# A change to a kernel

A Trainium2 kernel in Tile for eight cores. Each change is traced through the code before it is run; then its result is given, and at the end why.

## The kernel

This version passes the check below. Parts that the changes do not touch are left out, as marked.

~~~python
import numpy as np
import ml_dtypes
from concourse import bass, mybir
from concourse.libnrt import ArmIdentity
from concourse.kernels.custom_comms.operand import get_peer_info
F32 = mybir.dt.float32
BF = mybir.dt.bfloat16
FH = mybir.dt.float16
ALU = mybir.AluOpType
ACT = mybir.ActivationFunctionType
AX = mybir.AxisListType
PSUM = bass.MemoryType.PSUM
ENG = mybir.EngineType
H, HD, D, T, NB, E, F = 16, 64, 128, 128, 2, 8, 512
EPS = 1e-5
TEMP = 0.9
SC2 = float(D**-0.5)
def input_shard_spec():
    ax = ("core_a", "core_b", "hbm")
    return {"x": (ax, None, None), "ctx_1024": (ax, None, None)}
def _constants():
    bf = ml_dtypes.bfloat16
    half = HD // 2
    inv = 1.0 / 10000.0 ** (np.arange(0, HD, 2, dtype=np.float32) / HD)
    tok = np.concatenate([np.arange(0, T, 2), np.arange(1, T, 2)])
    ang = tok.astype(np.float32)[:, None] * inv[None, :]
    cos = np.tile(np.cos(ang).T, (4, 1))
    sin = np.tile(np.sin(ang).T, (4, 1))
# ... lines 29 to 33 left out
    row0[0, :] = 1.0
    cs = np.concatenate([cos, sin], axis=1).astype(np.float16)
    sr = np.concatenate([row0, sel.reshape(128, 512)], axis=1).astype(bf)
    mask = (np.triu(np.ones((T, T), np.float32), k=1) * np.float32(-1e10)).astype(np.float32)[tok]
    return cs, sr, mask
PLAN = """
tabe:A a0st:V a0mv:V a1st:V a1mv:V a0l:A a0r:A xn0:V wp0:V warm15:P xt0:P xnT0:V ps:pq000:P wp1:V ps:pq010:P
a1l:A a1r:A raw000:A xn1:V xt1:P xnT1:V m300:V m000:V ps:pq011:P raw010:A m301:V m001:G ps:pq001:P raw011:A
ps:pq101:P raw101:A m101:V ps:pv11:P m201:V rot010:V raw001:A rot011:G ps:pq110:P raw110:A ps:pq111:P m011:G
ps:pq100:P raw100:A m100:V m200:V raw111:A ps:pv01:P m310:G ps:pv00:P m110:V v00:A m010:V v01:A rot001:V
rot000:V v11:A m111:V m211:V m210:V m311:G rot101:G rot110:V warm13:P S0:P nm01:V w1p5:G rot100:V nm03:V
rot111:V nm02:V nm00:V ps:pv10:P warm15:P S1:P warm1:P nt0:P v10:A nm11:V cx0st:V nm10:V nmT0:A warm1:P ST0:P
pt01:A cx0mv:V cc0:G nm13:V nm12:V warm2:P ct0:P pt00:A ps:op01:P ctxT0:V pt02:A pt03:A nt1:P nmT1:V w1p6:G
ps:op00:P ST1:P rs00:V rs01:V ps:op02:P cx1st:V osb00:V ps:ot00:P osb01:V ps:op03:P rs02:V osb02:V pt12:A
ot00:A pa0:P rs03:V osb03:V pt10:A ps:ot01:P ps:ot02:P pb00:P ot01:A ot02:V pt13:A ps:ot03:P ot03:V w1p1:G
ps:op10:P rs10:V osb10:V pt11:A pb01:P pb02:P pb03:P ps:op11:P qT0:A cx1mv:V w1p0:G gwf:G b0st:V w1p7:G rs11:V
b0mv:V b0l:A s20:P osb11:V b0r:A ps:op13:P ps:op12:P ns0:V ps:ot10:P rs12:V ot10:A ps:ot11:P pa1:P nb0:V
pb10:P cc1:G xp0:A osb12:V ot11:A w1p3:G rs13:V w1p2:G ps:ot12:P pT0:P osb13:V ct1:P ps:ot13:P pTs0:A o20:P
rq0:V w1p4:G ot12:A ot13:A x10:V pb11:P y0:V ctxT1:A c0mv:V c0l:V pb12:P c0r:G pb13:P b1st:V qT1:V tabg:A
b1mv:V warm3:P s21:P b1l:V x2p0:V warm1:P xpt0:P b1r:G x20:A ns1:V xf0:P nb1:V x2T0:A ps:hp01:P xfs0:V tz1:A
tu1:V tr1:V hT01:A ps:hp00:P lg0:P l0:V ps:hp03:P xp1:V ps:hp05:P ps:hp04:P hT00:A m80:V hT03:A pT1:P
ps:hp07:P ps:hp06:P gn0:V pTs1:V o21:P x11:V rq1:V ps:hp02:P y1:V th0:A hT05:A fy00:P hT04:A hT02:A c1mv:V
fy03:P hT07:A fy05:P tg0:V c1l:V fy01:P c1r:G g0:V acc00:V fy02:P fy07:P x2p1:V acc01:V xpt1:P hT06:A x21:A
x2b0:G acc02:V acc03:V fy04:P acc04:V xf1:P x2T1:A xfs1:A fy06:P acc05:V ps:hp10:P hT10:A lg1:P l1:V m81:V
ps:hp11:P hT11:A acc06:V ps:hp12:P gn1:V ps:hp13:P ps:hp14:P acc07:V x2b1:G d0st:V th1:A hT13:A tg1:V hT12:A
d0mv:V g1:V d0l:V d0r:G ps:hp16:P fy10:P acc10:V hT14:A t10:V fy11:P acc11:V ps:hp15:P t20:V fy12:P acc12:V
e0st:V fy13:P fy14:P ps:hp17:P hT15:A fy15:P acc13:V hT16:A e0mv:V acc14:V hT17:A fy16:P acc15:V fy17:P
acc16:V e0l:V e0r:G acc17:V tabe2:A d1st:V d1mv:V d1l:A res0:V d1r:A t11:V t21:V e1st:V e1mv:V e1l:A e1r:A
res1:V
"""
class Graph:
    def __init__(self):
        self.ops = {}
        self.cur = None
    def op(self, name, eng, fn, r=(), w=(), alloc=()):
        self.ops[name] = (tuple(eng), fn)
    def ready(self, name, t):
        pass
TANH_EXP = (False, True)
POOL_C = (True, True)
def build(g, env):
    nc, sbt, pst, C = env["nc"], env["sbt"], env["pst"], env["cn"]
    op = g.op
    V1 = lambda d: {"V": d}
    A1 = lambda d: {"A": d}
    P1 = lambda d: {"P": d}
    G1 = lambda d: {"G": d}
    VA = lambda v, a: {"V": v, "A": a}
    VG = lambda v, p: {"V": v, "G": p}
    def copy(e, out, in_):
        if e is nc.scalar:
            e.copy(out, in_)
        else:
            e.tensor_copy(out, in_)
    for name, t in dict(
        x=2.38, gcol=3.6, wq0=3.5, wq1=4.3, cs=4.5, wq2=5.3, sr=5.8, ctx=6.2, wout=7.7, rowsb=7.7, mask=8.3, w1r0=11.6, w1r1=14.8,
        gate=14.9, b2=15.0, w20=16.5, w21=18.1, lngb=18.4, gready=2.2,
    ).items():
        g.ready(name, t)
    def stats(key, src, reads):
        def f1(e):
            e.bn_stats(sbt(key + "st", [128, 6], F32)[:], src())
        def f2(e):
            e.bn_aggr(sbt(key + "mv", [128, 2], F32)[:], sbt(key + "st", [128, 6], F32)[:])
        op(key + "st", V1(0.2), f1, r=reads, w=[key + "st"])
        op(key + "mv", V1(0.075), f2, r=[key + "st"], w=[key + "mv"])
    def mv(key, i):
        return sbt(key + "mv", [128, 2], F32)[:, i : i + 1]
    def col(name):
        return sbt(name, [128, 1], F32)
    def rstd(key, pool, tab):
        if pool:
            op(key + "l", V1(0.075), lambda e: e.tensor_scalar(col(key + "l")[:], mv(key, 1), EPS, None, ALU.add), r=[key + "mv"], w=[key + "l"])
            op(
                key + "r", G1(0.51), lambda e: e.tensor_tensor(col(key + "r")[:], col(key + "l")[:], C["mhalf"][:], ALU.pow),
                r=[key + "l"], w=[key + "r"],
            )
        else:
            op(
                key + "l", A1(0.19), lambda e: e.activation(col(key + "l")[:], mv(key, 1), ACT.Ln, bias=C["epst"][:, 0:1]),
                r=[key + "mv"] + tab, w=[key + "l"],
            )
            op(
                key + "r", A1(0.095), lambda e: e.activation(col(key + "r")[:], col(key + "l")[:], ACT.Exp, scale=-0.5),
                r=[key + "l"] + tab, w=[key + "r"],
            )
# ... lines 120 to 122 left out
    MM = 0.07
    def wpt(i):
        return sbt(f"wp{i}", [128, 2, 16, 32], BF)
    for i in range(2):
        def fw(e, i=i):
            copy(e, wpt(i)[:], C["wqkv"][i][:].rearrange("p (h t f) -> p t h f", t=2, f=32))
        op(f"wp{i}", V1(0.335), fw, r=[f"wq{i}"], w=[f"wp{i}"])
    for b in range(NB):
        g.cur = b
# ... lines 132 to 134 left out
        def fxn(e, b=b, k=k):
            e.tensor_scalar(sbt(f"xn{b}", [128, D], FH)[:], C["x_sb"][:, b, :], mv(k, 0), col(k + "r")[:, 0:1], ALU.subtract, ALU.mult)
        op(f"xn{b}", V1(0.22), fxn, r=[k + "mv", k + "r"], w=[f"xn{b}"])
        def fxt(e, b=b):
            e.matmul(pst(f"ps:xt{b}", [128, T], F32)[:], lhsT=sbt(f"xn{b}", [128, D], FH)[:], rhs=C["permh"][:], start=True, stop=True)
        op(f"xt{b}", P1(MM), fxt, r=[f"xn{b}"], w=[f"ps:xt{b}"], alloc=[f"ps:xt{b}"])
        def fxe(e, b=b):
            e.tensor_scalar(
                sbt(f"xnT{b}", [128, T], FH)[:], pst(f"ps:xt{b}", None, None)[:], C["gcol"][:, 0:1], C["gcol"][:, 1:2], ALU.mult, ALU.add
            )
        op(f"xnT{b}", V1(0.25), fxe, r=[f"ps:xt{b}", "gcol"], w=[f"xnT{b}"])
        for i in range(2):
            for t in range(2):
                pq = f"ps:pq{b}{i}{t}"
                def fq(e, b=b, i=i, t=t, pq=pq):
                    for c in range(4):
                        e.matmul(
                            pst(pq, [128, 4, T], F32)[:, c], lhsT=wpt(i)[:, t, 4 * c : 4 * c + 4, :].rearrange("p h f -> p (h f)"),
                            rhs=sbt(f"xnT{b}", None, None)[:], start=True, stop=True, skip_group_check=True,
                        )
# ... lines 155 to 161 left out
            def tt(name, a, bb, o, b=b, i=i):
                def f(e):
                    def g_(n):
                        if n in ("cos", "sin"):
                            return C[n].unsqueeze(1).broadcast_to(sh)
                        return sbt(n, sh, FH)[:]
                    e.tensor_tensor(sbt(name, sh, FH)[:], g_(a), g_(bb), o)
                op(name, VG(0.335, 1.11), f, r=["cs" if n in ("cos", "sin") else n for n in (a, bb)], w=[name])
            n = f"{b}{i}"
            tt("m0" + n, "raw" + n + "0", "cos", ALU.mult)
            tt("m3" + n, "raw" + n + "0", "sin", ALU.mult)
            tt("m1" + n, "raw" + n + "1", "sin", ALU.mult)
            tt("m2" + n, "raw" + n + "1", "cos", ALU.mult)
            tt("rot" + n + "0", "m0" + n, "m1" + n, ALU.subtract)
            tt("rot" + n + "1", "m2" + n, "m3" + n, ALU.add)
        for i in range(2):
            pv = f"ps:pv{b}{i}"
            def fv(e, b=b, i=i, pv=pv):
                e.matmul(
                    pst(pv, [128, 8, HD], F32)[:], lhsT=sbt(f"xnT{b}", None, None)[:], rhs=C["wqkv"][2][:, 512 * i : 512 * i + 512],
                    start=True, stop=True,
                )
            op(pv, P1(4 * MM), fv, r=[f"xnT{b}", "wq2"], w=[pv], alloc=[pv])
            op(
                f"v{b}{i}", VA(0.6, 0.478),
                lambda e, b=b, i=i, pv=pv: copy(e, C["vsb"][b][:, 8 * i : 8 * i + 8, 0:HD], pst(pv, None, None)[:]),
                r=[pv, "gready"], w=[f"v{b}{i}"],
            )
        k = f"cx{b}"
        stats(k, lambda b=b: C["ctx_sb"][:, b, 0:D], ["ctx"])
        def fcc(e, b=b, k=k):
            e.tensor_scalar(C["cc"][b][:, 0:D], C["ctx_sb"][:, b, 0:D], mv(k, 0), None, ALU.subtract)
        op(f"cc{b}", VG(0.16, 0.3), fcc, r=[k + "mv"], w=[f"cc{b}"])
        op(
            f"ct{b}", P1(MM), lambda e, b=b: e.transpose(pst(f"ps:ct{b}", [128, T], FH)[:], C["cc"][b][:, 0:D], C["identh"][:]),
            r=[f"cc{b}"], w=[f"ps:ct{b}"], alloc=[f"ps:ct{b}"],
        )
        op(
            f"ctxT{b}", VA(0.2, 0.16), lambda e, b=b: copy(e, sbt(f"ctxT{b}", [128, T], FH)[:], pst(f"ps:ct{b}", None, None)[:]),
            r=[f"ps:ct{b}"], w=[f"ctxT{b}"],
        )
        rots = [f"rot{b}{i}{t}" for i in range(2) for t in range(2)]
        def rot(i, t, r, c, b=b):
            return sbt(f"rot{b}{i}{t}", None, None)[r, c, :]
        def fs(e, b=b, rot=rot):
            for c in range(4):
                for t in range(2):
                    for j in range(4):
                        r = slice(32 * j, 32 * j + 32)
                        e.matmul(
                            pst(f"ps:sp{b}{j}", [128, 4, T], F32)[:, c, :], lhsT=rot(0, t, r, c), rhs=rot(1, t, r, c),
                            start=(t == 0), stop=(t == 1), skip_group_check=True,
                        )
        sps = [f"ps:sp{b}{j}" for j in range(4)]
        op(f"S{b}", P1(8 * MM + 0.1), fs, r=rots, w=sps, alloc=sps)
        for j in range(4):
            op(
                f"nm{b}{j}", V1(0.6),
                lambda e, b=b, j=j: e.tensor_reduce(C["nm"][b][:, j, 0:4], pst(f"ps:sp{b}{j}", None, None)[:], AX.X, ALU.max, negate=True),
                r=[sps[j], "gready"], w=[f"nm{b}{j}"],
            )
        op(
            f"nt{b}", P1(0.1),
            lambda e, b=b: e.transpose(pst(f"ps:nt{b}", [128, T], BF)[:], C["nm"][b][:].rearrange("p j c -> p (j c)"), C["identb"][:]),
            r=[f"nm{b}{j}" for j in range(4)], w=[f"ps:nt{b}"], alloc=[f"ps:nt{b}"],
        )
        op(
            f"nmT{b}", VA(0.2, 0.16), lambda e, b=b: copy(e, sbt(f"nmT{b}", [128, T], BF)[:], pst(f"ps:nt{b}", None, None)[:]),
            r=[f"ps:nt{b}"], w=[f"nmT{b}"],
        )
        sts = [f"ps:st{b}{j}" for j in range(4)]
        def fst(e, b=b, rot=rot, sts=sts):
            for c in range(4):
                for t in range(3):
                    for j in range(4):
                        r = slice(32 * j, 32 * j + 32)
                        if t < 2:
                            lh, rh = rot(1, t, r, c), rot(0, t, r, c)
                        else:
                            lh, rh = C["sel"][r, c, :], sbt(f"nmT{b}", None, None)[r, :]
                        e.matmul(
                            pst(sts[j], [128, 4, T], F32)[:, c, :], lhsT=lh, rhs=rh, start=(t == 0), stop=(t == 2), skip_group_check=True
                        )
        op(f"ST{b}", P1(12 * MM + 0.1), fst, r=rots + ["sr", f"nmT{b}"], w=sts, alloc=sts)
        for j in range(4):
            op(
                f"pt{b}{j}", A1(0.478),
                lambda e, b=b, j=j, sts=sts: e.activation(
                    sbt(f"pt{b}{j}", [128, 4, T], FH)[:], pst(sts[j], None, None)[:], ACT.Exp, scale=HD**-0.5
                ),
                r=[sts[j], "tabe"], w=[f"pt{b}{j}"],
            )
            exp_ops.append(f"pt{b}{j}")
        aa = f"ps:aa{b}"
        def fpa(e, b=b, aa=aa):
            a = pst(aa, [128, 2, D], F32)
            xb = C["x_sb"][:, b, :]
            e.matmul(a[:, 0], lhsT=C["bout"], rhs=C["row0"], start=True, stop=False, skip_group_check=True)
            e.matmul(a[:, 0], lhsT=xb, rhs=C["permb"][:], start=False, stop=False, skip_group_check=True)
            e.matmul(a[:, 1], lhsT=C["row0"], rhs=C["bout"], start=False, stop=False, skip_group_check=True)
            e.matmul(a[:, 1], lhsT=C["permb"][:], rhs=xb, start=False, stop=False, skip_group_check=True)
        for j in range(4):
            o_ = f"ps:op{b}{j}"
            def fav(e, b=b, j=j, o_=o_):
                for c in range(4):
                    e.matmul(
                        pst(o_, [128, 4, HD + 1], F32)[:, c, :], lhsT=sbt(f"pt{b}{j}", None, None)[:, c, :], rhs=C["vsb"][b][:, 4 * c + j, :],
                        start=True, stop=True, skip_group_check=True,
                    )
            op(o_, P1(0.16), fav, r=[f"pt{b}{j}", f"v{b}0", f"v{b}1"], w=[o_], alloc=[o_])
            op(
                f"rs{b}{j}", V1(0.09), lambda e, b=b, j=j, o_=o_: e.reciprocal(sbt(f"rs{b}{j}", [128, 4], F32)[:], pst(o_, None, None)[:, :, HD]),
                r=[o_], w=[f"rs{b}{j}"],
            )
            def fn_(e, b=b, j=j, o_=o_):
                if e is nc.scalar:
                    for c in range(4):
                        e.activation(
                            sbt(f"osb{b}{j}", [128, 4, HD], FH)[:, c, :], pst(o_, None, None)[:, c, 0:HD], ACT.Copy,
                            scale=sbt(f"rs{b}{j}", None, None)[:, c : c + 1],
                        )
                    return
                e.tensor_tensor(
                    sbt(f"osb{b}{j}", [128, 4, HD], FH)[:], pst(o_, None, None)[:, :, 0:HD],
                    sbt(f"rs{b}{j}", None, None)[:].unsqueeze(2).broadcast_to([128, 4, HD]), ALU.mult,
                )
            op(f"osb{b}{j}", VA(0.335, 0.82), fn_, r=[o_, f"rs{b}{j}"], w=[f"osb{b}{j}"])
            ot_ = f"ps:ot{b}{j}"
            def fot(e, b=b, j=j, ot_=ot_):
                for i in range(2):
                    e.transpose(
                        pst(ot_, [128, 2, T], FH)[:, i, :], sbt(f"osb{b}{j}", None, None)[:, 2 * i : 2 * i + 2, :].rearrange("p h d -> p (h d)"),
                        C["identh"][:],
                    )
            op(ot_, P1(2 * MM), fot, r=[f"osb{b}{j}"], w=[ot_], alloc=[ot_])
            op(
                f"ot{b}{j}", VA(0.33, 0.264), lambda e, b=b, j=j, ot_=ot_: copy(e, sbt(f"ot{b}{j}", [128, 2, T], FH)[:], pst(ot_, None, None)[:]),
                r=[ot_], w=[f"ot{b}{j}"],
            )
            if j == 0:
                op(f"pa{b}", P1(4 * MM), fpa, r=["x", "rowsb", "sr", f"osb{b}0"], w=[aa], alloc=[aa])
            def fpb(e, b=b, j=j, aa=aa):
                a = pst(aa, None, None)
                for i in range(2):
                    last = j == 3 and i == 1
                    w_, o2_ = C["wout"][:, j, i, :], sbt(f"ot{b}{j}", None, None)[:, i, :]
                    e.matmul(a[:, 0], lhsT=w_, rhs=o2_, start=False, stop=last, skip_group_check=True)
                    e.matmul(a[:, 1], lhsT=o2_, rhs=w_, start=False, stop=last, skip_group_check=True)
            op(f"pb{b}{j}", P1(4 * MM), fpb, r=[f"ot{b}{j}", "wout"], w=[aa])
        op(
            f"qT{b}", VA(0.2, 0.16), lambda e, b=b, aa=aa: copy(e, sbt(f"qT{b}", [128, T], FH)[:], pst(aa, None, None)[:, 0]),
            r=[aa], w=[f"qT{b}"],
        )
        k = f"b{b}"
        stats(k, lambda aa=aa: pst(aa, None, None)[:, 1], [aa])
        tanh = TANH_EXP[b]
        rstd(k, tanh, ["tabe"])
        if not tanh:
            exp_ops += [k + "l", k + "r"]
        op(
            f"s2{b}", P1(MM),
            lambda e, b=b: e.matmul(
                pst(f"ps:s2{b}", [128, T], F32)[:], lhsT=sbt(f"qT{b}", None, None)[:], rhs=sbt(f"ctxT{b}", None, None)[:], start=True, stop=True
            ),
            r=[f"qT{b}", f"ctxT{b}"], w=[f"ps:s2{b}"], alloc=[f"ps:s2{b}"],
        )
        sc2 = SC2 * (0.5 if tanh else 1.0)
        op(
            f"ns{b}", V1(0.22),
            lambda e, b=b, sc2=sc2: e.tensor_tensor_reduce(
                sbt(f"ns{b}", [128, T], F32)[:], pst(f"ps:s2{b}", None, None)[:], C["maskt"][:], sc2, -3.0e38, ALU.add, ALU.max, col(f"mx{b}")[:]
            ),
            r=[f"ps:s2{b}", "mask"], w=[f"ns{b}"],
        )
        op(
            f"nb{b}", V1(0.13), lambda e, b=b, k=k: e.tensor_scalar(col(f"nb{b}")[:], col(f"mx{b}")[:], col(k + "r")[:, 0:1], -1.0, ALU.mult, ALU.mult),
            r=[f"ns{b}", k + "r"], w=[f"nb{b}"],
        )
        if tanh:
            f32t = lambda n, b=b: sbt(f"{n}{b}", [128, T], F32)[:]
            op(
                f"tz{b}", A1(0.39),
                lambda e, b=b, k=k, f32t=f32t: e.activation(f32t("tz"), f32t("ns"), ACT.Tanh, scale=col(k + "r")[:, 0:1], bias=col(f"nb{b}")[:, 0:1]),
                r=[f"nb{b}", f"ns{b}"], w=[f"tz{b}"],
            )
            gelu_ops.append(f"tz{b}")
            tanh_ops.append(f"tz{b}")
            op(f"tu{b}", V1(0.14), lambda e, f32t=f32t: e.tensor_scalar(f32t("tu"), f32t("tz"), -1.0, 1.0, ALU.mult, ALU.add), r=[f"tz{b}"], w=[f"tu{b}"])
            op(f"tr{b}", V1(0.2), lambda e, f32t=f32t: e.reciprocal(f32t("tr"), f32t("tu")), r=[f"tu{b}"], w=[f"tr{b}"])
            op(
                f"xp{b}", V1(0.2),
                lambda e, b=b, f32t=f32t: e.scalar_tensor_tensor(sbt(f"pb{b}", [128, T], FH)[:], f32t("tz"), 1.0, f32t("tr"), ALU.add, ALU.mult),
                r=[f"tr{b}", f"tz{b}"], w=[f"xp{b}"],
            )
        else:
            op(
                f"xp{b}", A1(0.48),
                lambda e, b=b, k=k: e.activation(
                    sbt(f"pb{b}", [128, T], FH)[:], sbt(f"ns{b}", None, None)[:], ACT.Exp, scale=col(k + "r")[:, 0:1], bias=col(f"nb{b}")[:, 0:1],
                    accum_out=col(f"rsum{b}")[:],
                ),
                r=[f"nb{b}", f"ns{b}", "tabe"], w=[f"xp{b}"],
            )
            exp_ops.append(f"xp{b}")
            op(f"rq{b}", V1(0.08), lambda e, b=b: e.reciprocal(col(f"rq{b}")[:], col(f"rsum{b}")[:]), r=[f"xp{b}"], w=[f"rq{b}"])
        op(
            f"x1{b}", V1(0.32),
            lambda e, b=b, k=k, aa=aa: e.tensor_scalar(
                sbt(f"x1{b}", [128, D], F32)[:], pst(aa, None, None)[:, 1], mv(k, 0), col(k + "r")[:, 0:1], ALU.subtract, ALU.mult
            ),
            r=[aa, k + "mv", k + "r"], w=[f"x1{b}"],
        )
        op(
            f"pT{b}", P1(MM), lambda e, b=b: e.transpose(pst(f"ps:pT{b}", [128, T], FH)[:], sbt(f"pb{b}", None, None)[:], C["identh"][:]),
            r=[f"xp{b}"], w=[f"ps:pT{b}"], alloc=[f"ps:pT{b}"],
        )
        op(
            f"pTs{b}", VA(0.2, 0.16), lambda e, b=b: copy(e, sbt(f"pTs{b}", [128, T], FH)[:], pst(f"ps:pT{b}", None, None)[:]),
            r=[f"ps:pT{b}"], w=[f"pTs{b}"],
        )
        op(
            f"o2{b}", P1(MM),
            lambda e, b=b: e.matmul(
                pst(f"ps:o2{b}", [128, D + 1], F32)[:], lhsT=sbt(f"pTs{b}", None, None)[:], rhs=C["cc"][b][:], start=True, stop=True
            ),
            r=[f"pTs{b}", f"cc{b}", "gready"], w=[f"ps:o2{b}"], alloc=[f"ps:o2{b}"],
        )
        if tanh:
            op(f"rq{b}", V1(0.08), lambda e, b=b: e.reciprocal(col(f"rq{b}")[:], pst(f"ps:o2{b}", None, None)[:, D : D + 1]), r=[f"ps:o2{b}"], w=[f"rq{b}"])
        op(
            f"y{b}", V1(0.26),
            lambda e, b=b: e.scalar_tensor_tensor(
                sbt(f"y{b}", [128, D], F32)[:], pst(f"ps:o2{b}", None, None)[:, 0:D], col(f"rq{b}")[:, 0:1], sbt(f"x1{b}", None, None)[:], ALU.mult, ALU.add
            ),
            r=[f"ps:o2{b}", f"rq{b}", f"x1{b}"], w=[f"y{b}"],
        )
        k = f"c{b}"
        op(
            k + "mv", V1(0.2),
            lambda e, b=b, k=k: e.tensor_tensor_reduce(
                sbt(f"yy{b}", [128, D], F32)[:], sbt(f"y{b}", None, None)[:], sbt(f"y{b}", None, None)[:], 1.0 / D, 0.0, ALU.mult, ALU.add,
                sbt(k + "mv", [128, 2], F32)[:, 1:2],
            ),
            r=[f"y{b}"], w=[k + "mv"],
        )
        rstd(k, POOL_C[b], ["tabe"])
        if not POOL_C[b]:
            exp_ops += [k + "l", k + "r"]
        def scaled(e, out, in_, r_):
            if e is nc.scalar:
                e.activation(out, in_, ACT.Copy, scale=r_)
            else:
                e.tensor_scalar(out, in_, r_, None, ALU.mult)
        op(
            f"x2p{b}", V1(0.2), lambda e, b=b, k=k: scaled(e, C["x2p"][b][:, 1:D], sbt(f"y{b}", None, None)[:, 1:D], col(k + "r")[:, 0:1]),
# ... lines 417 to 471 left out
    g.cur = None
# ... lines 473 to 480 left out
        g.cur = b
        for e_ in range(E):
            hp, yg = f"ps:hp{b}{e_}", f"ps:yg{b}{e_}"
            def fh(e, b=b, e_=e_, hp=hp):
                for c in range(4):
                    e.matmul(
                        pst(hp, [128, 4, T], F32)[:, c], lhsT=sbt("w1p%d" % e_, None, None)[:].rearrange("p (f c) -> p c f", c=4)[:, c, :],
                        rhs=sbt(f"x2T{b}", None, None)[:], start=True, stop=True, skip_group_check=True,
                    )
# ... lines 490 to 496 left out
            def fy(e, b=b, e_=e_, yg=yg):
                y_ = pst(yg, [128, D], F32)
                e.matmul(y_[:], lhsT=C["row0"], rhs=C["b2r"][:, D * e_ : D * e_ + D], start=True, stop=False, skip_group_check=True)
                for c in range(4):
                    e.matmul(
                        y_[:], lhsT=sbt(f"hT{b}{e_}", None, None)[:, c, :], rhs=C["w2"][:, e_, c, :], start=False, stop=(c == 3),
                        skip_group_check=True,
                    )
            op(f"fy{b}{e_}", P1(5 * MM), fy, r=[f"hT{b}{e_}", f"w2{e_ // 4}", "b2", "sr"], w=[yg], alloc=[yg])
            def fc(e, b=b, q=e_, yg=yg):
                yy = pst(yg, None, None)[:]
                ga = sbt(f"g{b}", None, None)[:, q : q + 1]
                a = sbt(f"acc{b}{q}", [128, D], F32)[:]
                if q == 0:
                    e.tensor_scalar(a, yy, ga, None, ALU.mult)
                else:
                    e.scalar_tensor_tensor(a, yy, ga, sbt(f"acc{b}{q - 1}", None, None)[:], ALU.mult, ALU.add)
            op(f"acc{b}{e_}", V1(0.26), fc, r=[yg, f"g{b}"] + ([f"acc{b}{e_ - 1}"] if e_ else []), w=[f"acc{b}{e_}"])
    g.cur = None
    op("tabe2", A1(1.28), lambda e: e.preload_act_table_set("natural_log_exp_and_others"), r=gelu_ops, w=["tabe2"])
    for b in range(NB):
        g.cur = b
# ... lines 519 to 543 left out
def kernel(tc, ins, outs):
    ins = {k: v[:] for k, v in ins.items()}
    nc = tc.nc
    out = outs[0][:]
    V, S, G, P, Q = nc.vector, nc.scalar, nc.gpsimd, nc.tensor, nc.sync
# ... lines 549 to 553 left out
    with tc.sbuf_pool(name="sb", bufs=1) as sb, tc.tile_pool(
        name="ps", bufs=1, space=PSUM
    ) as ps, tc.sbuf_pool(name="wk", bufs=2) as wk, tc.manual_schedule():
        wz = sb.tile([128, 384], FH, name="wz")
        V.memset(wz[:], 0.0)
        S.preload_act_table_set("natural_log_exp_and_others")
        x_sb = sb.tile([128, NB, D], BF, name="x_sb")
        Q.dma_start(out=x_sb[:], in_=ins["x"].rearrange("b t d -> t b d"))
        gcol = sb.tile([128, 2], BF, name="gcol")
        S.dma_start(out=gcol[:, 0:1], in_=ins["L0_attn_ln_gamma"].unsqueeze(1))
        S.dma_start(out=gcol[:, 1:2], in_=ins["L0_attn_ln_beta"].unsqueeze(1))
        wqkv = [sb.tile([128, 1024], BF, name=f"wqkv{i}") for i in range(3)]
# ... lines 566 to 568 left out
        csn = sb.tile([128, 256], FH, name="csn")
        S.dma_start(out=csn[:], in_=cs_d[:])
        cos, sin = csn[:, 0:128], csn[:, 128:256]
        Q.dma_start(out=wqkv[2][:], in_=wq_d[:, 2048:3072])
        sr = sb.tile([128, 640], BF, name="sr")
# ... lines 574 to 576 left out
        ctx_sb = sb.tile([128, NB, D], BF, name="ctx_sb")
        Q.dma_start(out=ctx_sb[:], in_=ins["ctx_1024"].rearrange("b t d -> t b d"))
        identf = sb.tile([128, 128], F32, name="identf")
# ... lines 580 to 583 left out
        epst = sb.tile([128, 1], F32, name="epst")
        V.memset(epst[:], EPS)
        mhalf = sb.tile([128, 1], F32, name="mhalf")
        V.memset(mhalf[:], -0.5)
        identh = sb.tile([128, 128], FH, name="identh")
        V.tensor_copy(identh[:], identf[:])
        identb = sb.tile([128, 128], BF, name="identb")
        V.tensor_copy(identb[:], identf[:])
        permh = sb.tile([128, 2, 64], FH, name="permh")
        V.tensor_copy(permh[:], identh[:].rearrange("t (p s) -> t s p", s=2))
        permb = sb.tile([128, 2, 64], BF, name="permb")
# ... lines 595 to 597 left out
        rows = sb.tile([128, 128 + E * D], BF, name="rows")
        G.memset(rows[:], 0.0)
        bout, b2r = rows[:, 0:128], rows[:, 128 : 128 + E * D]
        nm = [sb.tile([128, 4, 32], BF, name=f"nm{b}") for b in range(NB)]
        vsb = [sb.tile([128, H, HD + 1], FH, name=f"vsb{b}") for b in range(NB)]
        x2p = [sb.tile([128, D], FH, name=f"x2p{b}") for b in range(NB)]
        cc_t = [sb.tile([128, D + 1], FH, name=f"cc{b}") for b in range(NB)]
# ... lines 605 to 610 left out
        w1r = sb.tile([128, E, F], BF, name="w1r")
        wout = sb.tile([128, 4, 2, D], BF, name="wout")
        wo = ins["L0_attn_w_out"].rearrange("(i u j p) d -> u p j i d", i=2, u=2, j=4)
        w1 = sb.tile([128, E, F], BF, name="w1")
        w2 = sb.tile([128, E, 4, D], BF, name="w2")
        gw = sb.tile([128, E], BF, name="gw")
        bc = sb.tile([128, 264], BF, name="bc")
        maskt = sb.tile([128, 128], F32, name="maskt")
# ... lines 619 to 641 left out
        CN = dict(
            x_sb=x_sb, gcol=gcol, wqkv=wqkv, cos=cos, sin=sin, row0=row0, sel=sel, ctx_sb=ctx_sb, identf=identf, identh=identh,
            identb=identb, epst=epst, mhalf=mhalf, bout=bout, b2r=b2r, nm=nm, vsb=vsb, x2p=x2p, w1=w1, w1r=w1r, w2=w2, gw=gw,
            gb=gb, lng=lng, lnb=lnb, maskt=maskt, wout=wout, cc=cc_t, permh=permh, permb=permb,
        )
        gath = sb.tile([128, 8, 2 * D], BF, name="gath")
        ov = out.rearrange("(r b) (p s) d -> (b p) r (s d)", b=NB, s=2)
        oo = out.rearrange("(r b) (p s) d -> r b s p d", b=NB, s=2)
        def send(cc, b, res):
            recv = cc.sems[b]
            hs = slice(64 * b, 64 * b + 64)
            for arm in tc.SwitchCoreId([ENG.Pool, ENG.SP]):
                rank = arm.logical % 8
                chip = int(arm) - int(arm) % 8
                rank_of = {ArmIdentity(chip + k, n=512).logical % 8: ArmIdentity(chip + k, n=512) for k in range(8)}
                root = rank_of[0]
                if rank:
                    info = get_peer_info(arm.pa, root.pa)
                    for s_ in range(2):
                        cc.remote_dma(
                            gath[hs, rank, D * s_ : D * s_ + D], res[64 * s_ : 64 * s_ + 64], remote_sem=recv, pid=root.pa.pnc,
                            routing_id=root.pa.rid, dma_engine_mask=info.peer_dma_mask,
                        )
                else:
                    for s_ in range(2):
                        Q.dma_start(out=oo[0, b, s_], in_=res[64 * s_ : 64 * s_ + 64])
                    if b == 0:
                        cc.wait_entry_barrier(synchronizes=[gath[:]])
                    tot = 2 * sum(bin(get_peer_info(rank_of[k].pa, root.pa).peer_dma_mask).count("1") for k in range(1, 8))
                    cc.wait_inc(recv, tot, acquire=[gath[hs]])
                    G.dma_start(out=ov[hs, 1:8], in_=gath[hs, 1:8])
        V_, A_, P_, G_ = "V", "A", "P", "G"
        g = Graph()
        T_ = {}
        def sbt(name, shape, dt):
            if name not in T_:
                T_[name] = sb.tile(shape, dt, name=name)
            return T_[name]
        def pst(name, shape, dt):
            if name not in T_:
                T_[name] = ps.tile(shape, dt, name=name, tag="r", bufs=7)
            return T_[name]
        build(g, dict(nc=nc, sbt=sbt, pst=pst, cn=CN))
        plan = [p.split(":") if p.count(":") == 1 else p.rsplit(":", 1) for p in PLAN.split()]
        HS = {V_: V, A_: S, G_: G, P_: P}
        assert sorted(n for n, _ in plan if not n.startswith("warm")) == sorted(g.ops)
        wps = ps.tile([128, 256], F32, name="wps", tag="w", bufs=1)
        def issue(n, e):
            if n.startswith("warm"):
                for _ in range(int(n[4:])):
                    P.matmul(wps[:], lhsT=wz[:, 0:128], rhs=wz[:, 128:384], start=True, stop=True, skip_group_check=True)
                return
            engs, fn = g.ops[n]
            assert e in engs
            fn(HS[e])
        k = [n for n, _ in plan].index("res0") + 1
        for n, e in plan[:k]:
            issue(n, e)
        with tc.collective(replica_groups=[list(range(8))], shared_outs=[gath[:]], sems=2) as cc:
            send(cc, 0, T_["res0"])
            for n, e in plan[k:]:
                issue(n, e)
            send(cc, 1, T_["res1"])
~~~

## The check

Each version is built for the chip and then run in the instruction-level simulator with its race detector on. The run must end, and the outputs must be finite and agree with the reference within bounds. A version can fail by a data race, a semaphore race, a deadlock, NaN or inf, wrong values, a read of memory that it has not written, or a refusal by the build. The simulator fills memory that was never written with NaN and refuses most reads of bytes that still belong to an earlier tile. Tile gives a tile its slot at its first write; tiles of one tag take their slots in the order in which the code first writes them, while other ready work may be reordered; a deadlock over slots is found when the kernel is built.

## Change 1, to the kernel above

~~~diff
--- before.py
+++ after.py
@@ -37,41 +37,41 @@
     mask = (np.triu(np.ones((T, T), np.float32), k=1) * np.float32(-1e10)).astype(np.float32)[tok]
     return cs, sr, mask
 PLAN = """
-tabe:A a0st:V a0mv:V a1st:V a1mv:V a0l:A a0r:A xn0:V wp0:V warm15:P xt0:P xnT0:V ps:pq000:P wp1:V ps:pq010:P
-a1l:A a1r:A raw000:A xn1:V xt1:P xnT1:V m300:V m000:V ps:pq011:P raw010:A m301:V m001:G ps:pq001:P raw011:A
-ps:pq101:P raw101:A m101:V ps:pv11:P m201:V rot010:V raw001:A rot011:G ps:pq110:P raw110:A ps:pq111:P m011:G
-ps:pq100:P raw100:A m100:V m200:V raw111:A ps:pv01:P m310:G ps:pv00:P m110:V v00:A m010:V v01:A rot001:V
-rot000:V v11:A m111:V m211:V m210:V m311:G rot101:G rot110:V warm13:P S0:P nm01:V w1p5:G rot100:V nm03:V
-rot111:V nm02:V nm00:V ps:pv10:P warm15:P S1:P warm1:P nt0:P v10:A nm11:V cx0st:V nm10:V nmT0:A warm1:P ST0:P
-pt01:A cx0mv:V cc0:G nm13:V nm12:V warm2:P ct0:P pt00:A ps:op01:P ctxT0:V pt02:A pt03:A nt1:P nmT1:V w1p6:G
-ps:op00:P ST1:P rs00:V rs01:V ps:op02:P cx1st:V osb00:V ps:ot00:P osb01:V ps:op03:P rs02:V osb02:V pt12:A
-ot00:A pa0:P rs03:V osb03:V pt10:A ps:ot01:P ps:ot02:P pb00:P ot01:A ot02:V pt13:A ps:ot03:P ot03:V w1p1:G
-ps:op10:P rs10:V osb10:V pt11:A pb01:P pb02:P pb03:P ps:op11:P qT0:A cx1mv:V w1p0:G gwf:G b0st:V w1p7:G rs11:V
-b0mv:V b0l:A s20:P osb11:V b0r:A ps:op13:P ps:op12:P ns0:V ps:ot10:P rs12:V ot10:A ps:ot11:P pa1:P nb0:V
-pb10:P cc1:G xp0:A osb12:V ot11:A w1p3:G rs13:V w1p2:G ps:ot12:P pT0:P osb13:V ct1:P ps:ot13:P pTs0:A o20:P
-rq0:V w1p4:G ot12:A ot13:A x10:V pb11:P y0:V ctxT1:A c0mv:V c0l:V pb12:P c0r:G pb13:P b1st:V qT1:V tabg:A
-b1mv:V warm3:P s21:P b1l:V x2p0:V warm1:P xpt0:P b1r:G x20:A ns1:V xf0:P nb1:V x2T0:A ps:hp01:P xfs0:V tz1:A
-tu1:V tr1:V hT01:A ps:hp00:P lg0:P l0:V ps:hp03:P xp1:V ps:hp05:P ps:hp04:P hT00:A m80:V hT03:A pT1:P
-ps:hp07:P ps:hp06:P gn0:V pTs1:V o21:P x11:V rq1:V ps:hp02:P y1:V th0:A hT05:A fy00:P hT04:A hT02:A c1mv:V
-fy03:P hT07:A fy05:P tg0:V c1l:V fy01:P c1r:G g0:V acc00:V fy02:P fy07:P x2p1:V acc01:V xpt1:P hT06:A x21:A
-x2b0:G acc02:V acc03:V fy04:P acc04:V xf1:P x2T1:A xfs1:A fy06:P acc05:V ps:hp10:P hT10:A lg1:P l1:V m81:V
-ps:hp11:P hT11:A acc06:V ps:hp12:P gn1:V ps:hp13:P ps:hp14:P acc07:V x2b1:G d0st:V th1:A hT13:A tg1:V hT12:A
-d0mv:V g1:V d0l:V d0r:G ps:hp16:P fy10:P acc10:V hT14:A t10:V fy11:P acc11:V ps:hp15:P t20:V fy12:P acc12:V
-e0st:V fy13:P fy14:P ps:hp17:P hT15:A fy15:P acc13:V hT16:A e0mv:V acc14:V hT17:A fy16:P acc15:V fy17:P
-acc16:V e0l:V e0r:G acc17:V tabe2:A d1st:V d1mv:V d1l:A res0:V d1r:A t11:V t21:V e1st:V e1mv:V e1l:A e1r:A
-res1:V
+a0st:V a0mv:V tabe:A a0l:A a1st:V a1mv:V a0r:A a1l:A xn0:V a1r:A wp0:V warm15:P xt0:P xnT0:V ps:pq000:P
+raw000:A ps:pq001:P raw001:A xn1:V wp1:V xt1:P ps:pq011:P ps:pq010:P xnT1:V m000:V ps:pv10:P m200:V ps:pq111:P
+raw011:A m100:V ps:pq101:P m300:G m101:V m201:G ps:pq100:P ps:pq110:P raw010:A m001:V raw101:A ps:pv00:P
+raw111:A rot010:G raw100:A m301:V rot001:V raw110:A rot011:V ps:pv01:P rot000:V m210:V m310:G warm8:P ST0:P
+v01:A v00:A m011:V m110:V pt00:A cx0st:V cx1st:V pt01:A pt02:A warm4:P ps:op00:P m311:V m111:V cx1mv:V
+ps:pv11:P rs00:V m010:V m211:G ps:op01:P osb00:V ps:op02:P pt03:A rot110:V ps:ot00:P v11:A rs01:V pa0:P
+ps:op03:P rs02:V rot101:G osb01:V osb02:V rot100:G rs03:V w1p2:G ps:ot01:P ot00:A w1p3:G rot111:V pb00:P
+cx0mv:V v10:A ot01:A ps:ot02:P ST1:P ot02:A osb03:V ps:ot03:P w1p0:V w1p5:G cc0:V pb01:P pb02:P pt10:A ot03:V
+ct0:P ctxT0:V pb03:P ps:op10:P pt12:A qT0:A ps:op12:P b0st:V pt11:A cc1:G rs10:V b0mv:V rs12:V s20:P osb10:V
+w1p4:G warm1:P ps:op11:P b0l:A pa1:P b0r:A ns0:V rs11:V nb0:V ps:ot10:P pt13:A osb11:V osb12:V ps:op13:P
+ps:ot11:P ps:ot12:P rs13:V xp0:A kc0:V ot10:A pT0:P ot11:A pb10:P pTs0:A osb13:V rq0:V ps:ot13:P o20:P ot12:A
+x10:V ot13:A w1p6:G y0:V c0mv:V pb11:P pb12:P pb13:P c0l:V b1st:V gwf:G b1mv:V tabg:A qT1:V ct1:P b1l:V c0r:G
+x2p0:V x20:V b1r:G ctxT1:A warm6:P s21:P xpt0:P xf0:P x2T0:A ps:hp02:P ns1:V nb1:V ps:hp00:P w1p1:V w1p7:G
+ps:hp01:P xfs0:V tz1:A hT02:A tu1:V lg0:P ps:hp04:P hT01:A hT04:A tr1:V kc1:V l0:V xp1:V fy02:P m80:V gn0:V
+th0:A hT00:A pT1:P pTs1:V x11:V tg0:V ps:hp03:P ps:hp07:P o21:P hT07:A fy01:P ps:hp05:P rq1:V y1:V hT05:A
+fy00:P g0:V c1mv:V c1l:V hT03:A fy04:P acc00:V ps:hp06:P c1r:G fy05:P fy03:P acc01:V x21:A x2p1:V xpt1:P
+acc02:V hT06:A fy07:P xf1:P acc03:V ke1:V acc04:V fy06:P x2T1:A acc05:V acc06:V ps:hp10:P xfs1:A lg1:P
+ps:hp11:P hT10:A l1:V ps:hp12:P ps:hp13:P acc07:V m81:V hT11:A gn1:V d0st:V d0mv:V th1:A ps:hp14:P ps:hp15:P
+fy10:P hT12:A hT13:A tg1:V d0l:V hT14:A x2b1:G fy11:P d0r:G hT15:A g1:V t10:V fy12:P ps:hp16:P x2b0:G acc10:V
+fy13:P hT16:A ke0:V acc11:V t20:V fy14:P acc12:V ps:hp17:P hT17:A acc13:V e0st:V acc14:V e0mv:V fy15:P acc15:V
+kp0:P fy16:P kf0:V acc16:V tabe2:A e0l:V fy17:P kp1:P acc17:V d1st:V d1mv:V d1l:A e0r:G res0:V d1r:A t11:V
+t21:V e1st:V e1mv:V e1l:A e1r:A res1:V kf1:V
 """
 class Graph:
     def __init__(self):
         self.ops = {}
         self.cur = None
     def op(self, name, eng, fn, r=(), w=(), alloc=()):
-        self.ops[name] = (tuple(eng), fn)
+        self.ops[name] = (tuple(eng), fn, self.cur)
     def ready(self, name, t):
         pass
 TANH_EXP = (False, True)
+RS_LO, RS_HI = 1e-25, 1e25
 POOL_C = (True, True)
-def build(g, env):
+def build(g, env, safe):
     nc, sbt, pst, C = env["nc"], env["sbt"], env["pst"], env["cn"]
     op = g.op
     V1 = lambda d: {"V": d}
@@ -203,51 +203,56 @@
         rots = [f"rot{b}{i}{t}" for i in range(2) for t in range(2)]
         def rot(i, t, r, c, b=b):
             return sbt(f"rot{b}{i}{t}", None, None)[r, c, :]
-        def fs(e, b=b, rot=rot):
+        if safe:
+            sps = [f"ps:sp{b}{j}" for j in range(4)]
+            for j in range(4):
+                def fs(e, b=b, rot=rot, j=j):
+                    r = slice(32 * j, 32 * j + 32)
+                    for c in range(4):
+                        for t in range(2):
+                            e.matmul(
+                                pst(f"ps:sp{b}{j}", [128, 4, T], F32)[:, c, :], lhsT=rot(0, t, r, c), rhs=rot(1, t, r, c),
+                                start=(t == 0), stop=(t == 1), skip_group_check=True,
+                            )
+                op(f"S{b}{j}", P1(8 * MM), fs, r=rots, w=[sps[j]], alloc=[sps[j]])
+                op(
+                    f"nm{b}{j}", V1(0.6),
+                    lambda e, b=b, j=j: e.tensor_reduce(C["nm"][b][:, j, 0:4], pst(f"ps:sp{b}{j}", None, None)[:], AX.X, ALU.max, negate=True),
+                    r=[sps[j], "gready"], w=[f"nm{b}{j}"],
+                )
+            op(
+                f"nt{b}", P1(0.1),
+                lambda e, b=b: e.transpose(pst(f"ps:nt{b}", [128, T], BF)[:], C["nm"][b][:].rearrange("p j c -> p (j c)"), C["identb"][:]),
+                r=[f"nm{b}{j}" for j in range(4)], w=[f"ps:nt{b}"], alloc=[f"ps:nt{b}"],
+            )
+            op(
+                f"nmT{b}", VA(0.2, 0.16), lambda e, b=b: copy(e, sbt(f"nmT{b}", [128, T], BF)[:], pst(f"ps:nt{b}", None, None)[:]),
+                r=[f"ps:nt{b}"], w=[f"nmT{b}"],
+            )
+        sts = [f"ps:st{b}{j}" for j in range(4)]
+        def fst(e, js, b=b, rot=rot, sts=sts):
+            nt_ = 3 if safe else 2
             for c in range(4):
-                for t in range(2):
-                    for j in range(4):
-                        r = slice(32 * j, 32 * j + 32)
-                        e.matmul(
-                            pst(f"ps:sp{b}{j}", [128, 4, T], F32)[:, c, :], lhsT=rot(0, t, r, c), rhs=rot(1, t, r, c),
-                            start=(t == 0), stop=(t == 1), skip_group_check=True,
-                        )
-        sps = [f"ps:sp{b}{j}" for j in range(4)]
-        op(f"S{b}", P1(8 * MM + 0.1), fs, r=rots, w=sps, alloc=sps)
-        for j in range(4):
-            op(
-                f"nm{b}{j}", V1(0.6),
-                lambda e, b=b, j=j: e.tensor_reduce(C["nm"][b][:, j, 0:4], pst(f"ps:sp{b}{j}", None, None)[:], AX.X, ALU.max, negate=True),
-                r=[sps[j], "gready"], w=[f"nm{b}{j}"],
-            )
-        op(
-            f"nt{b}", P1(0.1),
-            lambda e, b=b: e.transpose(pst(f"ps:nt{b}", [128, T], BF)[:], C["nm"][b][:].rearrange("p j c -> p (j c)"), C["identb"][:]),
-            r=[f"nm{b}{j}" for j in range(4)], w=[f"ps:nt{b}"], alloc=[f"ps:nt{b}"],
-        )
-        op(
-            f"nmT{b}", VA(0.2, 0.16), lambda e, b=b: copy(e, sbt(f"nmT{b}", [128, T], BF)[:], pst(f"ps:nt{b}", None, None)[:]),
-            r=[f"ps:nt{b}"], w=[f"nmT{b}"],
-        )
-        sts = [f"ps:st{b}{j}" for j in range(4)]
-        def fst(e, b=b, rot=rot, sts=sts):
-            for c in range(4):
-                for t in range(3):
-                    for j in range(4):
+                for t in range(nt_):
+                    for j in js:
                         r = slice(32 * j, 32 * j + 32)
                         if t < 2:
                             lh, rh = rot(1, t, r, c), rot(0, t, r, c)
                         else:
                             lh, rh = C["sel"][r, c, :], sbt(f"nmT{b}", None, None)[r, :]
                         e.matmul(
-                            pst(sts[j], [128, 4, T], F32)[:, c, :], lhsT=lh, rhs=rh, start=(t == 0), stop=(t == 2), skip_group_check=True
+                            pst(sts[j], [128, 4, T], F32)[:, c, :], lhsT=lh, rhs=rh, start=(t == 0), stop=(t == nt_ - 1),
+                            skip_group_check=True,
                         )
-        op(f"ST{b}", P1(12 * MM + 0.1), fst, r=rots + ["sr", f"nmT{b}"], w=sts, alloc=sts)
+        if not safe:
+            op(f"ST{b}", P1(8 * MM + 0.1), lambda e, fst=fst: fst(e, range(4)), r=rots, w=sts, alloc=sts)
         for j in range(4):
+            if safe:
+                op(f"ST{b}{j}", P1(12 * MM), lambda e, fst=fst, j=j: fst(e, [j]), r=rots + ["sr", f"nmT{b}"], w=[sts[j]], alloc=[sts[j]])
             op(
                 f"pt{b}{j}", A1(0.478),
                 lambda e, b=b, j=j, sts=sts: e.activation(
-                    sbt(f"pt{b}{j}", [128, 4, T], FH)[:], pst(sts[j], None, None)[:], ACT.Exp, scale=HD**-0.5
+                    sbt(f"pt{b}{j}", [128, 4, T], BF)[:], pst(sts[j], None, None)[:], ACT.Exp, scale=HD**-0.5
                 ),
                 r=[sts[j], "tabe"], w=[f"pt{b}{j}"],
             )
@@ -270,7 +275,7 @@
                     )
             op(o_, P1(0.16), fav, r=[f"pt{b}{j}", f"v{b}0", f"v{b}1"], w=[o_], alloc=[o_])
             op(
-                f"rs{b}{j}", V1(0.09), lambda e, b=b, j=j, o_=o_: e.reciprocal(sbt(f"rs{b}{j}", [128, 4], F32)[:], pst(o_, None, None)[:, :, HD]),
+                f"rs{b}{j}", V1(0.09), lambda e, b=b, j=j, o_=o_: e.reciprocal(sbt(f"rs{b}", [128, 4, 4], F32)[:, j, :], pst(o_, None, None)[:, :, HD]),
                 r=[o_], w=[f"rs{b}{j}"],
             )
             def fn_(e, b=b, j=j, o_=o_):
@@ -278,12 +283,12 @@
                     for c in range(4):
                         e.activation(
                             sbt(f"osb{b}{j}", [128, 4, HD], FH)[:, c, :], pst(o_, None, None)[:, c, 0:HD], ACT.Copy,
-                            scale=sbt(f"rs{b}{j}", None, None)[:, c : c + 1],
+                            scale=sbt(f"rs{b}", None, None)[:, j, c : c + 1],
                         )
                     return
                 e.tensor_tensor(
                     sbt(f"osb{b}{j}", [128, 4, HD], FH)[:], pst(o_, None, None)[:, :, 0:HD],
-                    sbt(f"rs{b}{j}", None, None)[:].unsqueeze(2).broadcast_to([128, 4, HD]), ALU.mult,
+                    sbt(f"rs{b}", None, None)[:, j, :].unsqueeze(2).broadcast_to([128, 4, HD]), ALU.mult,
                 )
             op(f"osb{b}{j}", VA(0.335, 0.82), fn_, r=[o_, f"rs{b}{j}"], w=[f"osb{b}{j}"])
             ot_ = f"ps:ot{b}{j}"
@@ -298,6 +303,7 @@
                 f"ot{b}{j}", VA(0.33, 0.264), lambda e, b=b, j=j, ot_=ot_: copy(e, sbt(f"ot{b}{j}", [128, 2, T], FH)[:], pst(ot_, None, None)[:]),
                 r=[ot_], w=[f"ot{b}{j}"],
             )
+        for j in range(4):
             if j == 0:
                 op(f"pa{b}", P1(4 * MM), fpa, r=["x", "rowsb", "sr", f"osb{b}0"], w=[aa], alloc=[aa])
             def fpb(e, b=b, j=j, aa=aa):
@@ -308,6 +314,32 @@
                     e.matmul(a[:, 0], lhsT=w_, rhs=o2_, start=False, stop=last, skip_group_check=True)
                     e.matmul(a[:, 1], lhsT=o2_, rhs=w_, start=False, stop=last, skip_group_check=True)
             op(f"pb{b}{j}", P1(4 * MM), fpb, r=[f"ot{b}{j}", "wout"], w=[aa])
+        if not safe:
+            s16 = [128, 16]
+            op(
+                f"kc{b}", V1(0.08),
+                lambda e, b=b: e.tensor_scalar(
+                    sbt(f"kc{b}", s16, F32)[:], sbt(f"rs{b}", None, None)[:].rearrange("p j c -> p (j c)"), RS_LO, RS_HI, ALU.max, ALU.min
+                ),
+                r=[f"rs{b}{j}" for j in range(4)], w=[f"kc{b}"],
+            )
+            op(
+                f"ke{b}", V1(0.08),
+                lambda e, b=b: e.tensor_tensor(
+                    sbt(f"ke{b}", s16, BF)[:], sbt(f"kc{b}", s16, F32)[:], sbt(f"rs{b}", None, None)[:].rearrange("p j c -> p (j c)"), ALU.is_equal
+                ),
+                r=[f"kc{b}"], w=[f"ke{b}"],
+            )
+            op(
+                f"kp{b}", P1(0.03),
+                lambda e, b=b: e.matmul(pst(f"ps:kp{b}", [1, 16], F32)[:], lhsT=C["ones"][:, 0:1], rhs=sbt(f"ke{b}", None, None)[:], start=True, stop=True),
+                r=[f"ke{b}"], w=[f"ps:kp{b}"], alloc=[f"ps:kp{b}"],
+            )
+            op(
+                f"kf{b}", V1(0.09),
+                lambda e, b=b: e.tensor_reduce(sbt(f"kf{b}", [1, 1], mybir.dt.int32)[:], pst(f"ps:kp{b}", None, None)[:], AX.X, ALU.min),
+                r=[f"ps:kp{b}"], w=[f"kf{b}"],
+            )
         op(
             f"qT{b}", VA(0.2, 0.16), lambda e, b=b, aa=aa: copy(e, sbt(f"qT{b}", [128, T], FH)[:], pst(aa, None, None)[:, 0]),
             r=[aa], w=[f"qT{b}"],
@@ -319,6 +351,13 @@
         if not tanh:
             exp_ops += [k + "l", k + "r"]
         op(
+            f"x1{b}", V1(0.32),
+            lambda e, b=b, k=k, aa=aa: e.tensor_scalar(
+                sbt(f"x1{b}", [128, D], F32)[:], pst(aa, None, None)[:, 1], mv(k, 0), col(k + "r")[:, 0:1], ALU.subtract, ALU.mult
+            ),
+            r=[aa, k + "mv", k + "r"], w=[f"x1{b}"],
+        )
+        op(
             f"s2{b}", P1(MM),
             lambda e, b=b: e.matmul(
                 pst(f"ps:s2{b}", [128, T], F32)[:], lhsT=sbt(f"qT{b}", None, None)[:], rhs=sbt(f"ctxT{b}", None, None)[:], start=True, stop=True
@@ -364,13 +403,6 @@
             )
             exp_ops.append(f"xp{b}")
             op(f"rq{b}", V1(0.08), lambda e, b=b: e.reciprocal(col(f"rq{b}")[:], col(f"rsum{b}")[:]), r=[f"xp{b}"], w=[f"rq{b}"])
-        op(
-            f"x1{b}", V1(0.32),
-            lambda e, b=b, k=k, aa=aa: e.tensor_scalar(
-                sbt(f"x1{b}", [128, D], F32)[:], pst(aa, None, None)[:, 1], mv(k, 0), col(k + "r")[:, 0:1], ALU.subtract, ALU.mult
-            ),
-            r=[aa, k + "mv", k + "r"], w=[f"x1{b}"],
-        )
         op(
             f"pT{b}", P1(MM), lambda e, b=b: e.transpose(pst(f"ps:pT{b}", [128, T], FH)[:], sbt(f"pb{b}", None, None)[:], C["identh"][:]),
             r=[f"xp{b}"], w=[f"ps:pT{b}"], alloc=[f"ps:pT{b}"],
@@ -681,24 +713,59 @@
             if name not in T_:
                 T_[name] = ps.tile(shape, dt, name=name, tag="r", bufs=7)
             return T_[name]
-        build(g, dict(nc=nc, sbt=sbt, pst=pst, cn=CN))
+        build(g, dict(nc=nc, sbt=sbt, pst=pst, cn=CN), False)
         plan = [p.split(":") if p.count(":") == 1 else p.rsplit(":", 1) for p in PLAN.split()]
         HS = {V_: V, A_: S, G_: G, P_: P}
         assert sorted(n for n, _ in plan if not n.startswith("warm")) == sorted(g.ops)
-        wps = ps.tile([128, 256], F32, name="wps", tag="w", bufs=1)
+        ones = sb.tile([128, 1], BF, name="ones")
+        V.memset(ones[:], 1.0)
+        CN["ones"] = ones
         def issue(n, e):
             if n.startswith("warm"):
+                wps = ps.tile([128, 256], F32, name="wps", tag="w", bufs=1)
                 for _ in range(int(n[4:])):
                     P.matmul(wps[:], lhsT=wz[:, 0:128], rhs=wz[:, 128:384], start=True, stop=True, skip_group_check=True)
                 return
-            engs, fn = g.ops[n]
+            engs, fn, _ = g.ops[n]
             assert e in engs
             fn(HS[e])
-        k = [n for n, _ in plan].index("res0") + 1
+        def fallback(b):
+            own = {}
+            shared = ("rot", "ctxT", "w1p", "gwf", "res")
+            def sbt2(name, shape, dt):
+                if name.startswith(shared):
+                    return sbt(name, shape, dt)
+                if name not in own:
+                    own[name] = sb.tile(shape, dt, name=name + "f")
+                return own[name]
+            def pst2(name, shape, dt):
+                if name not in own:
+                    own[name] = ps.tile(shape, dt, name=name + "f", tag="w", bufs=1)
+                return own[name]
+            g2 = Graph()
+            build(g2, dict(nc=nc, sbt=sbt2, pst=pst2, cn=CN), True)
+            names = list(g2.ops)
+            done = False
+            for n in names[names.index("S%d0" % b) :]:
+                engs, fn, cur = g2.ops[n]
+                if cur == b and not n.startswith(("cx", "cc", "ct")):
+                    fn(HS[engs[0]])
+        def check(b):
+            n_ok = nc.values_load(T_["kf%d" % b][0:1, 0:1], min_val=0, max_val=128)
+            with tc.If(n_ok < 128):
+                fallback(b)
+        names = [n for n, _ in plan]
+        gel = [n for n in names if n.startswith(("hT", "th", "tz"))]
+        k = max(names.index(n) for n in gel + ["res0", "kf0"]) + 1
+        if names.index("tabe2") < k:
+            plan.insert(k - 1, plan.pop(names.index("tabe2")))
+            k -= 1
         for n, e in plan[:k]:
             issue(n, e)
+        check(0)
         with tc.collective(replica_groups=[list(range(8))], shared_outs=[gath[:]], sems=2) as cc:
             send(cc, 0, T_["res0"])
             for n, e in plan[k:]:
                 issue(n, e)
+            check(1)
             send(cc, 1, T_["res1"])
~~~

### Trace

1. Hunks in order.
 - PLAN is replaced. It drops `S`, `nm`, `nt` and `nmT`, and adds `kc`, `ke`, `kp` and `kf` per batch.
 - `Graph.op` stores `self.cur`. `RS_LO`/`RS_HI` are new, and `build` gains `safe`.
 - The max pass exists only under `safe`, split per `j`. `fst` runs 2 terms when unsafe, and `pt` becomes BF.
 - `rs{b}{j}` becomes one tile `rs{b}` [128,4,4].
 - `pa`/`pb` move to a second `j` loop. The `k*` operations are added. `x1` moves ahead of `s2`.
 - `ones` is added and `wps` is made per warm call. `fallback` and `check` are added, using tag `w` with bufs=1. `tabe2` is moved past `res0`.

2. Does the two-term score group close? For unsafe, `nt_ = 2`: t=0 has start, t=1 has `stop=(t == nt_ - 1)`. For c=0..3 each column block is 128 fp32, 512 bytes, and the four fill one 2 KiB bank. The first-write flag clears bits over the whole bank, but block c is complete before c+1 starts, so no sum is lost. The j row tiles use four separate tiles, so four banks. The accumulation is sound.

3. Is softmax without the maximum still right? The numerator and the ones column of `vsb` use the same `pt`, so the ratio is unchanged. BF has fp32 range, and its rounding is about 2^-9 per weight, averaged over 128. `pt` BF against `vsb` FH mixes two 16-bit types, as `fq` does with `wpt` BF and `xnT` FH. Large scores are meant for the flag test. No wrong value is established.

4. Does the new PLAN exceed the 7 slots of tag `r`?
 - Early: after `ps:pq110` the live tiles are pq010, pv10, pq111, pq101, pq100, pq110, six in all. The raw copies bring this to pv10 and pv00, then pv01 makes three.
 - `ST0` adds four: exactly 7.
 - Then v01, v00, pt00, pt01 and pt02 leave pv10 and st03. op00, pv11 and op01 make five.
 - Before `ST1`: v10 and the ot01 copy have freed theirs; aa0, op03 and ot02 are live. Four more make 7 again. `osb03` and the ot02 copy follow without needing a new slot.
 - Middle: at `ot10` the live tiles are aa0, aa1, st13, op12, op11 and ot10, six. `ot12` and later `pT0` also reach six.
 - Late: fy04, fy05, fy03 with yg02, yg01 and hp06 make six; acc01 then frees one before xpt1. The tail stays at five or fewer, kp0 and kp1 included.
 No allocation needs an eighth bank, so this possible deadlock closes for the printed tiles.

5. Are producers issued before readers? rot010 needs m001 and m101, both earlier; rot011 needs m201 and m301, earlier; rot000 and rot001 likewise. All of batch 1's rots precede `ST1` (rot111 is last). cc0 precedes ct0. rs00 to rs03 precede kc0; rs10 to rs13 precede kc1. ke0, kp0, kf0 are in order, and ke1, kp1, kf1 too. The moved `x11` comes after b1r and before y1. No read of unwritten bytes appears.

6. Are the new operations legal? `kc` clamps [128,16] fp32 SBUF on V. `ke` compares to BF 1 or 0; its two inputs start at partition 0. `kp` contracts `ones` [128,1] with `ke` [128,16], giving [1,16] fp32 in PSUM. `kf` takes the minimum over 16 columns into int32 in SBUF: 128 when all is well. `ones` is set by `V.memset` before the plan is issued, and `CN["ones"]` is the same dictionary the lambdas read. `values_load` has bound 0..128, which holds.

7. Can `rs{b}` race through partial writes? `rs00` writes `[:, 0, :]` and `osb00` reads the same slice; `kc0` reads all sixteen after the four writes. Tile tracks these.

8. Where does `tabe2` land? With k = index(res0)+1, popping shifts res0 to k-2 and insertion is at k-1; then k drops by one, so the first loop ends at res0 and tabe2 comes after `check(0)`. Yet `d1l:A`, a Ln, lies before res0, with the gelu set active. Would it read a missing function? The Trainium skill's ScalarE page says such an ACTIVATE gives wrong output silently, but that a compiler pass puts a load before each activation needing one. The explicit operation is a preload, so the cost is time. This closes on that pass.

9. Does one `w` slot deadlock the fallback at build? S00 then nm00, S01 then nm01, and so on; nt then nmT; ST0j then pt0j; op, rs, osb, then ot and its copy. The second loop allocates aa only after all ot copies. qT, b0st and the moved x1 read aa before s2 allocates. s2→ns, pT→pTs, o2→y (in batch 1 also rq). hp and yg go per expert. The xpt, xf, lg and hT lines are left out, so their order cannot be checked. Earlier `wps` tiles are released at each warm call's end. PSUM is 7+1 banks.

10. Does the fallback read unwritten names? rot, ctxT, w1p, gwf and res come from the main tiles; `cc`, `vsb` and `x_sb` from C. pt, osb, stats, mv and col are rewritten after `S{b}0` under their own names. Operations with `cur` None are skipped, and w1p is shared.

11. Space, roughly. Constants, weights and gather about 62 KiB; raw, m and rot 32; per-batch rest about 27 each, 54; fallback copies about 25 each, 50 (pt 4096, osb and ot 4096, hT 8192 if 16-bit, acc 4096, remainder about 4.6 KiB). That is about 198 of roughly 208 KiB. Left-out tiles prevent an exact total, so this stays a moderate risk without evidence of overflow.

12. Ordering at the sends: kf0 and `check(0)` precede `send(0)`; `check(1)` follows kf1 and precedes `send(1)`. The receive semaphores and gather halves are unchanged. In an ordinary run n_ok is 128 and the branch is not taken, so res is the main path's.

13. Weighing: no printed fault survives. The riskiest new access is the fallback's single-slot chain, closed in the printed part by moving `x1` before `s2` and `pa` after the `ot` loop; SBUF room comes second. The forecast is a pass, with doubt resting on left-out lines.

Verdict before the run: it passes the check (chance of passing: 75 in 100).

### Result

The version passed the check.

## Why change 1 passed

A near version deadlocked:

~~~text
concourse.bass_interp.DeadlockException: Deadlock detected!
Tile ps:sp00f_1079 (needed by I-1078, BassTileConditionalBlock from kernel.py::750) is waiting for a slot of tag 'r' of pool 'ps' (bufs=7); only 1 of that tag's slots is held (by ps:kp1_1050), but this control-flow block can't start until as many are free as its body uses.
If the tiles on a line above must be live at the same time, raise bufs= for their tag or give some of them another tag.
Core 0, ins I-1466, InstRemoteDMABroadcastHostgenTriggerAnt from kernel.py::761 deadlocked waiting for instruction I-1078, BassTileConditionalBlock from kernel.py::750 to start in instruction I-1466
[cut]
~~~

From that version to this one:

~~~diff
--- before.py
+++ after.py
@@ -205,16 +205,15 @@
             return sbt(f"rot{b}{i}{t}", None, None)[r, c, :]
         if safe:
-            def fs(e, b=b, rot=rot):
-                for c in range(4):
-                    for t in range(2):
-                        for j in range(4):
-                            r = slice(32 * j, 32 * j + 32)
+            sps = [f"ps:sp{b}{j}" for j in range(4)]
+            for j in range(4):
+                def fs(e, b=b, rot=rot, j=j):
+                    r = slice(32 * j, 32 * j + 32)
+                    for c in range(4):
+                        for t in range(2):
                             e.matmul(
                                 pst(f"ps:sp{b}{j}", [128, 4, T], F32)[:, c, :], lhsT=rot(0, t, r, c), rhs=rot(1, t, r, c),
                                 start=(t == 0), stop=(t == 1), skip_group_check=True,
                             )
-            sps = [f"ps:sp{b}{j}" for j in range(4)]
-            op(f"S{b}", P1(8 * MM + 0.1), fs, r=rots, w=sps, alloc=sps)
-            for j in range(4):
+                op(f"S{b}{j}", P1(8 * MM), fs, r=rots, w=[sps[j]], alloc=[sps[j]])
                 op(
                     f"nm{b}{j}", V1(0.6),
@@ -232,8 +231,9 @@
             )
         sts = [f"ps:st{b}{j}" for j in range(4)]
-        def fst(e, b=b, rot=rot, sts=sts):
+        def fst(e, js, b=b, rot=rot, sts=sts):
+            nt_ = 3 if safe else 2
             for c in range(4):
-                for t in range(3 if safe else 2):
-                    for j in range(4):
+                for t in range(nt_):
+                    for j in js:
                         r = slice(32 * j, 32 * j + 32)
                         if t < 2:
@@ -242,8 +242,12 @@
                             lh, rh = C["sel"][r, c, :], sbt(f"nmT{b}", None, None)[r, :]
                         e.matmul(
-                            pst(sts[j], [128, 4, T], F32)[:, c, :], lhsT=lh, rhs=rh, start=(t == 0), stop=(t == (2 if safe else 1)), skip_group_check=True
+                            pst(sts[j], [128, 4, T], F32)[:, c, :], lhsT=lh, rhs=rh, start=(t == 0), stop=(t == nt_ - 1),
+                            skip_group_check=True,
                         )
-        op(f"ST{b}", P1((12 if safe else 8) * MM + 0.1), fst, r=rots + (["sr", f"nmT{b}"] if safe else []), w=sts, alloc=sts)
+        if not safe:
+            op(f"ST{b}", P1(8 * MM + 0.1), lambda e, fst=fst: fst(e, range(4)), r=rots, w=sts, alloc=sts)
         for j in range(4):
+            if safe:
+                op(f"ST{b}{j}", P1(12 * MM), lambda e, fst=fst, j=j: fst(e, [j]), r=rots + ["sr", f"nmT{b}"], w=[sts[j]], alloc=[sts[j]])
             op(
                 f"pt{b}{j}", A1(0.478),
@@ -300,4 +304,5 @@
                 r=[ot_], w=[f"ot{b}{j}"],
             )
+        for j in range(4):
             if j == 0:
                 op(f"pa{b}", P1(4 * MM), fpa, r=["x", "rowsb", "sr", f"osb{b}0"], w=[aa], alloc=[aa])
@@ -347,4 +352,11 @@
             exp_ops += [k + "l", k + "r"]
         op(
+            f"x1{b}", V1(0.32),
+            lambda e, b=b, k=k, aa=aa: e.tensor_scalar(
+                sbt(f"x1{b}", [128, D], F32)[:], pst(aa, None, None)[:, 1], mv(k, 0), col(k + "r")[:, 0:1], ALU.subtract, ALU.mult
+            ),
+            r=[aa, k + "mv", k + "r"], w=[f"x1{b}"],
+        )
+        op(
             f"s2{b}", P1(MM),
             lambda e, b=b: e.matmul(
@@ -392,11 +404,4 @@
             exp_ops.append(f"xp{b}")
             op(f"rq{b}", V1(0.08), lambda e, b=b: e.reciprocal(col(f"rq{b}")[:], col(f"rsum{b}")[:]), r=[f"xp{b}"], w=[f"rq{b}"])
-        op(
-            f"x1{b}", V1(0.32),
-            lambda e, b=b, k=k, aa=aa: e.tensor_scalar(
-                sbt(f"x1{b}", [128, D], F32)[:], pst(aa, None, None)[:, 1], mv(k, 0), col(k + "r")[:, 0:1], ALU.subtract, ALU.mult
-            ),
-            r=[aa, k + "mv", k + "r"], w=[f"x1{b}"],
-        )
         op(
             f"pT{b}", P1(MM), lambda e, b=b: e.transpose(pst(f"ps:pT{b}", [128, T], FH)[:], sbt(f"pb{b}", None, None)[:], C["identh"][:]),
@@ -716,7 +721,7 @@
         V.memset(ones[:], 1.0)
         CN["ones"] = ones
-        wps = ps.tile([128, 256], F32, name="wps", tag="w", bufs=1)
         def issue(n, e):
             if n.startswith("warm"):
+                wps = ps.tile([128, 256], F32, name="wps", tag="w", bufs=1)
                 for _ in range(int(n[4:])):
                     P.matmul(wps[:], lhsT=wz[:, 0:128], rhs=wz[:, 128:384], start=True, stop=True, skip_group_check=True)
@@ -736,5 +741,5 @@
             def pst2(name, shape, dt):
                 if name not in own:
-                    own[name] = ps.tile(shape, dt, name=name + "f", tag="r", bufs=7)
+                    own[name] = ps.tile(shape, dt, name=name + "f", tag="w", bufs=1)
                 return own[name]
             g2 = Graph()
@@ -742,5 +747,5 @@
             names = list(g2.ops)
             done = False
-            for n in names[names.index("S%d" % b) :]:
+            for n in names[names.index("S%d0" % b) :]:
                 engs, fn, cur = g2.ops[n]
                 if cur == b and not n.startswith(("cx", "cc", "ct")):
~~~

The riskiest spot is the conditional fallback's PSUM demand. In the near version, `pst2` used `tag="r", bufs=7`. Its message says the conditional block "can't start until as many are free as its body uses", while one `r` slot was held by `ps:kp1`. `kp1:P` stands before `res0` in PLAN, while its only reader, `kf1:V`, is issued after `check(0)`, so that slot could not come free before the block. The remote DMA broadcast trigger at the `tc.collective` line then waited for that block.

Here `pst2` uses `tag="w", bufs=1`, so the block needs no `r` slot and the held `kp1` cannot stop it. `wps` is now created inside each warm call, so no single warm tile spans the kernel.

One slot suffices only if fallback tiles live one at a time. The per-`j` split of `S` and `ST`, each part now issued just before its own `nm` or `pt`, gives that for scores. The second `for j in range(4)` opens `aa` after every `ot` copy, and `x1` before `s2` ends `aa`'s last read before the next first write. The near run shows the `r` failure only; that the old joint `S` would jam a single slot is not run. The rule about block entry comes from the message. Fallback numerics are not shown by this result.

On a chip. No chip run of this version is shown, and a pass in the simulator leaves that open.

The trace in hindsight. The forecast was right. Step 9, with the move of `x1` and `pa` named again in step 13, reached the one-slot chain, but never the message's point that this conditional block could not start until as many slots were free as its body uses, nor the held `kp1`. Step 8 holds: `tabe2` precedes `res0`, so the pop moves `res0` to k-2, the insert puts `tabe2` at k-1, and after k drops by one `tabe2` is first in the second loop, after `check(0)`. Its "d1l:A" is then issued before the preload, which the step closed only on a compiler pass. Step 11's sizes were guesses; the pass settles space. Steps 9 and 11 rested on left-out lines. Step 4's "The tail stays at five or fewer" is too low just after `acc01`: if `xpt1` and `xf1`, whose lines are left out, each take a slot, each brings the count back to six, which still fits in seven.

To carry over. When a Tile conditional block allocates PSUM tiles and uses none from outside it, check that as many of its tag's slots as its body uses can be free at entry, and that with one slot, where `tc.manual_schedule()` fixes the order as here, each tile's last read precedes the next tile's first write.
